# A change to a kernel

A Trainium2 kernel in raw Bass. Each change is traced through the code before it is run; then its result is given, and at the end why.

## The inputs

From the reference program:

~~~python
kernel_name = 'mk_macaron_d1_jaxref_r4_b3d023'
~~~

The reference program's inputs, by name, type and shape:

~~~text
L0_attn_x: float32 [2, 4096, 256]
L0_attn_Wk: float32 [256, 256]
L0_attn_bk: float32 [256]
L0_attn_Wv: float32 [256, 256]
L0_attn_bv: float32 [256]
L0_attn_ln_g: float32 [256]
L0_attn_ln_b: float32 [256]
L0_attn_Wo: float32 [256, 256]
L0_attn_bo: float32 [256]
L0_ffn_W_r: float32 [256, 256]
L0_ffn_W_k: float32 [256, 256]
L0_ffn_W_v: float32 [256, 256]
L0_ffn_mu_r: float32 [256]
L0_ffn_mu_k: float32 [256]
~~~

## The kernel

This version passes the check below. Parts that the changes do not touch are left out, as marked.

~~~python
from contextlib import ExitStack
import concourse.bass as bass
from concourse import mybir
F32 = mybir.dt.float32
F32R = mybir.dt.float32r
BF16 = mybir.dt.bfloat16
I32 = mybir.dt.int32
ALU = mybir.AluOpType
ACT = mybir.ActivationFunctionType
P = 128
LN_EPS = 1e-5
NORM_EPS = 1e-12
STAT = 6
def need(engine, semaphore, count):
    if isinstance(count, int) and count <= 0:
        return
    engine.wait_ge(semaphore, count)
def rounds(engine, n, before, peel, body):
    def has(done, left):
        return lambda b, d: b + d >= -2 * done and b + d < 2 * (left + 1)
    for done in range(before):
        body(done, has(done, peel))
    with engine.Fori(before, n - peel) as j:
        body(j, has(before, peel))
    for left in reversed(range(peel)):
        body(n - 1 - left, has(n, left))
def at(j, b, d):
    return j + (b + d) // 2, (b + d) % 2
def macaron(nc, x, w_kv, w_o, w_r, w_k, w_v, columns, out):
    B, L, D = x.shape
    FC = D // P
    NT = L // P
    Q = D // 4
    CT = 4
    CW = CT * P
    NJ = NT // CT
    NP = NT // 2
    NS = B * NJ
    MS = B * NP
    assert B == 2 and D == 2 * P and L % CW == 0
    with ExitStack() as ctx:
        def sb(name, shape, dt=F32):
            return ctx.enter_context(nc.sbuf_tensor(name, shape, dt))
        def sem(name):
            return ctx.enter_context(nc.semaphore(name))
# ... lines 46 to 55 left out
        bias = cols[:, 4 * FC:]
# ... lines 57 to 59 left out
        bias3 = sb("bias3", [P, 3 * D], BF16)
        ones = sb("ones", [P, P], BF16)
        ident = sb("ident", [P, P])
        upto = sb("upto", [P, P])
        after = sb("after", [P, P])
        zeros = sb("zeros", [P, D])
        pos = sb("pos", [P, NT], I32)
        eps4 = sb("eps4", [P, NP, 4])
        minus_half = sb("minus_half", [P, CT])
        minus_one = sb("minus_one", [P, CT])
        eps_tile = sb("eps_tile", [P, CT])
        spare = sb("spare", [P, 1])
# ... lines 72 to 87 left out
        kact = sb("kact", [P, FC, CW])
        gating_buffers = sb("gating_buffers", [P, 2, CT * D])
        gate, gated = (gating_buffers[:, i, :].rearrange("p (t n) -> p t n", n=D) for i in range(2))
        n_st = sb("n_st", [P, 2, 4, STAT])
        n_mv = sb("n_mv", [P, 2, 4, 2])
        n_var = sb("n_var", [P, 2, 4])
        n_std = sb("n_std", [P, 2, 4])
        n_rstd = sb("n_rstd", [P, 2, 4])
        n_shift = sb("n_shift", [P, 2, 4])
        n_gain = sb("n_gain", [P, 2, 2])
        m_xn = sb("m_xn", [P, 2, D])
        m_xnT = sb("m_xnT", [P, FC, 2 * P])
        ksq = sb("ksq", [P, 2, D])
# ... lines 101 to 109 left out
        ret = sb("ret", [P, 2, 2, D])
        normed = sb("normed", [P, 2, D])
        normedT = sb("normedT", [P, FC, 2 * P])
        bank = [ctx.enter_context(nc.psum_tensor(f"bank{i}", [P, 2, 512], F32)) for i in range(4)]
# ... lines 114 to 118 left out
        o_bank = bank[0][:, 1, :].rearrange("p (t n) -> p t n", t=2)
# ... lines 120 to 123 left out
        def tiles(tile, n):
            return res[:, bass.ds(tile * D, n * D)].rearrange("p (t n) -> p t n", n=D)
# ... lines 126 to 136 left out
        mem_ready = sem("mem_ready")
# ... lines 138 to 142 left out
        FFN_SEMS = ["st_done", "stats_done", "var_done", "rstd_done", "shift_done", "xn_done", "T_done", "carry_done", "xnT_done",
                    "diff_done", "xk_done", "xkhi_done", "xklo_done", "xr_done", "xrhi_done", "xrlo_done", "k_done",
                    "relu_done", "kact_done", "r_done", "gate_done", "v_done", "gated_done", "res_done"]
        ffn_sems = [{n: sem(f"f{i}_{n}") for n in FFN_SEMS} for i in range(2)]
        MEM_SEMS = ["st_done", "st_ret_done", "mv_done", "var_done", "std_done", "rstd_done", "scales_done", "xn_done", "T_done", "xnT_done",
                    "res_done", "K_done", "V_done", "ksq_done", "khalf_done", "ksum_done", "knorm_done", "kmax_done",
                    "kinv_done", "khat_done", "normed_done", "nT_done", "normedT_done", "O_done", "x_done"]
        m = {n: sem(f"m_{n}") for n in MEM_SEMS}
        def for_tiles(name):
            return [sem(f"m_{name}{i}_done") for i in range(2)]
        bprod_done, bhalf_done, bound_done = for_tiles("bprod"), for_tiles("bhalf"), for_tiles("bound")
        rprod_done, rhalf_done, ret_done = for_tiles("rprod"), for_tiles("rhalf"), for_tiles("ret")
        upto_done, after_done = for_tiles("upto"), for_tiles("after")
        def capped(count):
            return min(count, MS) if isinstance(count, int) else count
        def x_ready(engine, stage, b, j):
            if stage == 0:
                engine.wait_ge(x_in[b], 16 * (j + 1))
# ... lines 161 to 232 left out
            done = ffn_sems[1]["res_done"]
# ... lines 234 to 247 left out
        def _(dve):
# ... lines 249 to 262 left out
            def prepare_memory():
# ... lines 264 to 271 left out
                                        ALU.subtract).then_inc(bias_lines_ready, 1)
                for f in range(FC):
                    nc.vector.tensor_scalar(wo[:, f, :], wo[:, f, :], lng[:, f:f + 1], None, ALU.mult)
                nc.vector.tensor_scalar(eps4[:, :, 0:2], pos[:, :].rearrange("p (j i) -> p j i", i=2), LN_EPS, None, ALU.mult)
                nc.vector.memset(eps4[:, :, 2:4], LN_EPS).then_inc(mem_ready, 1)
            def ffn(stage):
                e = ffn_sems[stage]
                xT_ps = transpose_banks[stage]
# ... lines 280 to 317 left out
                def own_wait(s):
                    need(dve, e["shift_done"], s - 1)
                    dve.wait_ge(e["st_done"], s + 1)
                    nc.vector.memset(spare[:, :], 0.0)
                def stats_of(j, b):
                    stats(j, b)
                    own_wait(2 * j + b)
                    aggregate(j, b)
                def first_mix(meanwhile):
                    difference(0, 0)
                    mix_key(0, 0, 0)
                    mix_key(0, 0, 1)
                    meanwhile()
                    mix_receptance(0, 0, 0)
                    mix_receptance(0, 0, 1)
                    key_low(dve, nc.vector, e, 0, 0)
# ... lines 334 to 350 left out
                            mix_receptance(nj, nb, 1)
                        if has(b, 4):
                            stats_of(j + 2, b)
                def steps():
                    rounds(dve, NJ, 1, 2, body)
                def last_gating():
                    gating(NJ - 1, 1)
                def last_blocks():
                    dve.wait_ge(e["gate_done"], NS)
                    dve.wait_ge(e["res_done"], NS - 1)
                    for h in range(2):
                        span = slice(h * CT // 2, (h + 1) * CT // 2)
                        dve.wait_ge(e["v_done"], 2 * (NS - 1) + h + 1)
                        nc.vector.tensor_tensor(gated[:, span, :], v_tok[:, span, :], gate[:, span, :],
                                                ALU.mult).then_inc(e["gated_done"], 1)
                        dve.wait_ge(e["gated_done"], NS + h)
                        t = tiles(2 * NT - CT + h * CT // 2, CT // 2)
                        nc.vector.tensor_tensor(t, t, gated[:, span, :], ALU.add).then_inc(last_done, 1)
                return stats_of, first_mix, steps, last_gating, last_blocks
            def mem():
                def ln_stats_res(r, ret_at, res_at):
                    if res_at is not None:
                        jj, q = res_at
                        need(dve, m["res_done"], capped(r - 1))
                        t = tiles(q * NT + jj * 2, 2)
                        for i in range(2):
                            nc.vector.bn_stats(n_st[:, q, 2 + i, :], t[:, i, :]).then_inc(m["st_done"], 1)
                def ln_stats_ret(r, ret_at, res_at):
                    if ret_at is not None:
                        need(dve, m["res_done"], capped(r - 1))
                        need(dve, m["normed_done"], r - 5)
                        pj, q = ret_at
                        for i in range(2):
                            dve.wait_ge(ret_done[i], r - 3)
                            nc.vector.bn_stats(n_st[:, q, i, :], ret[:, q, i, :]).then_inc(m["st_ret_done"], 1)
                def own_stats(r, ret_at, res_at):
                    if res_at is not None:
                        dve.wait_ge(m["st_done"], 2 * (r + 1))
                    if ret_at is not None:
                        dve.wait_ge(m["st_ret_done"], 2 * (r - 3))
                def ln_span(ret_at, res_at):
                    return (ret_at or res_at)[1], (0 if ret_at is not None else 2), (4 if res_at is not None else 2)
                def ln_moments(r, ret_at, res_at):
                    q, lo, hi = ln_span(ret_at, res_at)
                    for i in range(lo, hi):
                        last = nc.vector.bn_aggr(n_mv[:, q, i, :], n_st[:, q, i, :])
                    last.then_inc(m["mv_done"], 1)
                def ln_variance(r, ret_at, res_at):
                    q, lo, hi = ln_span(ret_at, res_at)
                    dve.wait_ge(m["mv_done"], r + 1)
                    pj = ret_at[0] if ret_at is not None else 0
                    nc.vector.tensor_tensor(n_var[:, q, lo:hi], n_mv[:, q, lo:hi, 1],
                                            eps4[:, bass.ds(pj, 1), lo:hi].rearrange("p j i -> p (j i)"), ALU.add).then_inc(m["var_done"], 1)
                def ln_inverse(r, ret_at, res_at):
                    q, lo, hi = ln_span(ret_at, res_at)
                    dve.wait_ge(m["std_done"], r + 1)
                    nc.vector.reciprocal(n_rstd[:, q, lo:hi], n_std[:, q, lo:hi]).then_inc(m["rstd_done"], 1)
                def ln_scales(r, ret_at, res_at):
                    q, lo, hi = ln_span(ret_at, res_at)
                    dve.wait_ge(m["rstd_done"], r + 1)
                    if res_at is not None:
                        nc.vector.tensor_scalar(n_gain[:, q, :], n_rstd[:, q, 2:4], 1.0, None, ALU.add)
                    nc.vector.scalar_tensor_tensor(n_shift[:, q, lo:hi], n_mv[:, q, lo:hi, 0], -1.0, n_rstd[:, q, lo:hi],
                                                   ALU.mult, ALU.mult).then_inc(m["scales_done"], 1)
                def ln_all(r, ret_at, res_at):
                    for step in (ln_moments, ln_variance, ln_inverse, ln_scales):
                        step(r, ret_at, res_at)
                def key_max(j, b):
                    dve.wait_ge(m["knorm_done"], 2 * j + b + 1)
                    nc.vector.tensor_scalar(knorm[:, :, :], knorm[:, :, :], NORM_EPS, None, ALU.max).then_inc(m["kmax_done"], 1)
                def key_inverse(j, b):
                    s = 2 * j + b
                    dve.wait_ge(m["kmax_done"], s + 1)
                    need(dve, m["khat_done"], s)
                    nc.vector.reciprocal(kinv[:, :, :], knorm[:, :, :]).then_inc(m["kinv_done"], 1)
# ... lines 426 to 439 left out
                def bind(j, b, i):
                    s = 2 * j + b
                    dve.wait_ge(m["khat_done"], s + 1)
                    dve.wait_ge(m["V_done"], s + 1)
                    need(dve, bound_done[i], s)
                    all_products(bprod, b, i, values[b][:, i, :], bprod_done[i])
                def retrieve(j, b, i):
                    s = 2 * j + b
                    need(dve, ret_done[i], s)
                    dve.wait_ge(upto_done[i], s + 1)
                    all_products(rprod, b, i, memory[b], rprod_done[i])
                def first_layernorms(start, end):
                    dve.wait_ge(ffn_sems[0]["res_done"], B)
                    for r in range(start, end):
                        where = None, (r // 2, r % 2)
                        ln_stats_res(r, *where)
                        own_stats(r, *where)
                        ln_all(r, *where)
                def first_bind():
                    key_max(0, 0)
                    key_inverse(0, 0)
                    key_unit(0, 0)
                    bind(0, 0, 0)
                    bind(0, 0, 1)
                    key_max(0, 1)
                    key_inverse(0, 1)
                    dve.wait_ge(ffn_sems[0]["res_done"], NS)
                def body(j, has, start_last):
                    for b in range(2):
                        s = 2 * j + b
                        if not has(b, 1):
                            start_last()
                        where = at(j, b, -1) if has(b, -1) else None, at(j, b, 3) if has(b, 3) else None
                        if has(b, 1):
                            key_unit(*at(j, b, 1))
                        ln_stats_res(s + 3, *where)
                        if has(b, 1):
                            bind(*at(j, b, 1), 0)
                        retrieve(j, b, 0)
                        ln_stats_ret(s + 3, *where)
                        own_stats(s + 3, *where)
                        if has(b, 1):
                            bind(*at(j, b, 1), 1)
                        ln_moments(s + 3, *where)
                        ret_halves(nc.vector, j, b, 0)
                        ln_variance(s + 3, *where)
                        ret_total(nc.vector, j, b, 0)
                        ln_inverse(s + 3, *where)
                        if has(b, 2):
                            key_max(j + 1, b)
                        retrieve(j, b, 1)
                        ln_scales(s + 3, *where)
                        if has(b, 2):
                            key_inverse(j + 1, b)
                def steps(start_last):
                    rounds(dve, NP, 2, 2, lambda j, has: body(j, has, start_last))
                def last_layernorm():
                    where = (NP - 1, 1), None
                    ln_stats_ret(MS + 3, *where)
                    own_stats(MS + 3, *where)
                    ln_all(MS + 3, *where)
                return first_layernorms, first_bind, steps, last_layernorm
            stats_of, first_mix, ffn_steps, last_gating, _ = ffn(0)
            first_layernorms, first_bind, mem_steps, last_layernorm = mem()
            nc.vector.memset(ones[:, :], 1.0)
            stats_of(0, 0)
            split_weights_high()
# ... lines 507 to 509 left out
            split_weights_low(1, 2)
            stats_of(1, 0)
            ffn_steps()
            first_layernorms(0, 1)
            last_gating()
            first_layernorms(1, 3)
            first_bind()
            stats_of, first_mix, ffn_steps, _, last_blocks = ffn(1)
            def first_stats():
                stats_of(0, 0)
                stats_of(0, 1)
            mem_steps(first_stats)
            first_mix(last_layernorm)
            stats_of(1, 0)
            ffn_steps()
            last_blocks()
        @block.scalar
        def _(act):
            tables = 0
            def load_table(function):
                nonlocal tables
                need(act, table_loaded, tables)
                nc.scalar.activation(spare_act[:, :], eps_tile[:, 0:1], function).then_inc(table_loaded, 1)
                tables += 1
            def ffn(stage):
# ... lines 535 to 537 left out
                def evict_xT(j, b, first):
                    s = 2 * j + b
                    act.wait_ge(e["T_done"], s + 1)
                    need(act, e["diff_done"], s - 1)
                    if not first:
                        nc.scalar.copy(xnT[:, b, :, 0:1], xnT[:, b, :, CW:CW + 1]).then_inc(e["carry_done"], 1)
                        act.wait_ge(e["carry_done"], s - 1)
                    nc.scalar.copy(xnT[:, b, :, 1:CW + 1], xT_ps).then_inc(e["xnT_done"], 1)
                def normalize(j, b):
                    s = 2 * j + b
                    act.wait_ge(e["shift_done"], s + 1)
                    need(act, e["T_done"], s - 1)
                    t = tiles(b * NT + j * CT, CT)
                    for i in range(CT):
                        last = nc.scalar.activation(xn[:, b, i, :], t[:, i, :], ACT.Identity, bias=shift[:, b, i:i + 1],
                                                    scale=rstd[:, b, i:i + 1])
                    last.then_inc(e["xn_done"], 1)
# ... lines 555 to 574 left out
                def first_block(before_key, after_key):
                    evict_xT(0, 0, True)
                    normalize(0, 1)
                    before_key()
                    key_high(0, 0)
                    after_key()
                    receptance_high(0, 0)
                    evict_xT(0, 1, True)
                    if stage == 1:
                        load_table(ACT.Sigmoid)
                def body(j, has):
                    for b in range(2):
# ... lines 587 to 597 left out
                        if has(b, 2):
                            evict_xT(j + 1, b, False)
                def steps():
                    rounds(act, NJ, 1, 2, body)
                return normalize, first_block, steps
            def mem():
                def std(r, q, lo, hi):
                    act.wait_ge(m["var_done"], r + 1)
                    nc.scalar.activation(n_std[:, q, lo:hi], n_var[:, q, lo:hi], ACT.Sqrt).then_inc(m["std_done"], 1)
                def normalize(j, b):
                    s = 2 * j + b
                    act.wait_ge(m["scales_done"], s + 1)
                    need(act, m["T_done"], s)
                    t = tiles(b * NT + j * 2, 2)
                    for i in range(2):
                        last = nc.scalar.activation(m_xn[:, i, :], t[:, i, :], ACT.Identity, bias=n_shift[:, b, 2 + i:3 + i],
                                                    scale=n_rstd[:, b, 2 + i:3 + i])
                    last.then_inc(m["xn_done"], 1)
                def add_normalized(j, b):
                    t = tiles(b * NT + j * 2, 2)
                    for i in range(2):
                        last = nc.scalar.activation(t[:, i, :], t[:, i, :], ACT.Identity, bias=n_shift[:, b, 2 + i:3 + i],
                                                    scale=n_gain[:, b, i:i + 1])
                    last.then_inc(m["res_done"], 1)
                def evict_xT(j, b):
                    s = 2 * j + b
                    act.wait_ge(m["T_done"], s + 1)
                    need(act, m["V_done"], s)
                    nc.scalar.copy(m_xnT[:, :, :], t_bank).then_inc(m["xnT_done"], 1)
                def key_square(j, b):
                    s = 2 * j + b
                    act.wait_ge(m["K_done"], s + 1)
                    need(act, m["ksum_done"], s)
                    nc.scalar.activation(ksq[:, :, :], keys, ACT.Square).then_inc(m["ksq_done"], 1)
                def key_norm(j, b):
                    s = 2 * j + b
                    act.wait_ge(m["ksum_done"], s + 1)
                    need(act, m["kinv_done"], s)
                    nc.scalar.activation(knorm[:, :, :], ksum[:, :, 0:Q], ACT.Sqrt).then_inc(m["knorm_done"], 1)
                def ret_normalize(j, b):
                    s = 2 * j + b
                    act.wait_ge(m["scales_done"], s + 5)
                    need(act, m["nT_done"], s)
                    for i in range(2):
                        last = nc.scalar.activation(normed[:, i, :], ret[:, b, i, :], ACT.Identity, bias=n_shift[:, b, i:i + 1],
                                                    scale=n_rstd[:, b, i:i + 1])
                    last.then_inc(m["normed_done"], 1)
                def store_x(j, b):
                    act.wait_ge(m["O_done"], 2 * j + b + 1)
                    nc.scalar.copy(tiles(b * NT + j * 2, 2), o_bank).then_inc(m["x_done"], 1)
                def evict_nT(j, b):
                    s = 2 * j + b
                    act.wait_ge(m["nT_done"], s + 1)
                    need(act, m["O_done"], s)
                    nc.scalar.copy(normedT[:, :, :], rt_bank).then_inc(m["normedT_done"], 1)
                def first_keys():
                    load_table(ACT.Sqrt)
                    std(0, 0, 2, 4)
                    normalize(0, 0)
                    evict_xT(0, 0)
                    add_normalized(0, 0)
                    std(1, 1, 2, 4)
                    normalize(0, 1)
                    std(2, 0, 2, 4)
                    key_square(0, 0)
                    evict_xT(0, 1)
                    key_norm(0, 0)
                    add_normalized(0, 1)
                    key_square(0, 1)
                    key_norm(0, 1)
                    normalize(1, 0)
                def body(j, has):
                    for b in range(2):
                        ahead, behind = has(b, 2), has(b, -2)
                        if behind:
                            ret_normalize(j - 1, b)
                        if ahead:
                            evict_xT(j + 1, b)
                        if behind:
                            evict_nT(j - 1, b)
                        if has(b, -3):
                            store_x(*at(j, b, -3))
                        if ahead:
                            add_normalized(j + 1, b)
                            key_square(j + 1, b)
                        std(2 * j + b + 3, 1 - b, 0 if has(b, -1) else 2, 4 if has(b, 3) else 2)
                        if ahead:
                            key_norm(j + 1, b)
                        if has(b, 3):
                            normalize(*at(j, b, 3))
                def steps():
                    rounds(act, NP, 2, 2, body)
                def last_but_one():
                    store_x(NP - 2, 1)
                    evict_nT(NP - 1, 0)
                def last_layernorm():
                    std(MS + 3, 1, 0, 2)
                    ret_normalize(NP - 1, 1)
                    store_x(NP - 1, 0)
                    evict_nT(NP - 1, 1)
                def last_store():
                    store_x(NP - 1, 1)
                return first_keys, ret_normalize, steps, last_but_one, last_layernorm, last_store
            act.wait_ge(consts_pool, POOL_CONSTS)
            load_table(ACT.Sigmoid)
            normalize, first_block, ffn_steps = ffn(0)
            first_keys, ret_normalize, mem_steps, last_but_one, last_layernorm, last_store = mem()
            normalize(0, 0)
            first_block(lambda: None, lambda: None)
            act.wait_ge(bias_rows_ready, 1)
# ... lines 708 to 713 left out
            ret_normalize(NP - 1, 0)
            act.wait_ge(shift_zeroed, 1)
            first_block(last_but_one, last_layernorm)
            last_store()
            ffn_steps()
        @block.gpsimd
        def _(pool):
# ... lines 721 to 748 left out
                    nc.gpsimd.tensor_tensor(rstd[:, b, :], mv[:, b, :, 1], eps_tile[:, :], ALU.add).then_inc(e["var_done"], 1)
                    pool.wait_ge(e["var_done"], s + 1)
                    nc.gpsimd.tensor_tensor(rstd[:, b, :], rstd[:, b, :], minus_half[:, :], ALU.pow).then_inc(e["rstd_done"], 1)
# ... lines 752 to 762 left out
                    nc.gpsimd.tensor_tensor(t, t, gated, ALU.add).then_inc(e["res_done"], 1)
                def first_block():
                    receptance_low(0, 0)
                    inverse_std(1, 0)
                def body(j, has):
                    for b in range(2):
                        if has(b, 3):
                            inverse_std(*at(j, b, 3))
                        if has(b, -1):
                            residual(*at(j, b, -1))
                        if has(b, 1):
                            key_low(pool, nc.gpsimd, e, *at(j, b, 1))
                            receptance_low(*at(j, b, 1))
                def steps():
                    rounds(pool, NJ, 1, 2, body)
                    if stage == 0:
                        residual(NJ - 1, 1)
# ... lines 780 to 818 left out
        def _(pe):
# ... lines 820 to 840 left out
            def ffn(stage):
# ... lines 842 to 844 left out
                def transposes(j, b):
                    s = 2 * j + b
                    pe.wait_ge(e["xn_done"], s + 1)
                    need(pe, e["xnT_done"], s)
                    need(pe, e["xr_done"], FC * s)
                    for f in range(FC):
                        for i in range(CT):
                            last = nc.tensor.transpose(xT_ps[:, f, i * P:(i + 1) * P], xn[:, b, i, f * P:(f + 1) * P], ident[:, :])
                    last.then_inc(e["T_done"], 1)
# ... lines 854 to 882 left out
                def body(j, has):
                    for b in range(2):
# ... lines 885 to 888 left out
                        if stage == 1 and first:
                            pe.wait_ge(m["x_done"], MS)
                        receptance(j, b)
                        if stage == 0 and first:
                            pe.wait_ge(bias_rows_ready, 2)
                        value(j, b)
                        if has(b, 2):
                            transposes(j + 1, b)
                def steps():
                    rounds(pe, NJ, 1, 2, body)
                return transposes, steps
            def mem(ffn_transposes):
                def transposes(j, b):
                    s = 2 * j + b
                    pe.wait_ge(m["xn_done"], s + 1)
                    need(pe, m["xnT_done"], s)
                    for f in range(FC):
                        for i in range(2):
                            last = nc.tensor.transpose(t_bank[:, f, i * P:(i + 1) * P], m_xn[:, i, f * P:(f + 1) * P], ident[:, :])
                    last.then_inc(m["T_done"], 1)
# ... lines 909 to 942 left out
                def output(j, b):
                    s = 2 * j + b
                    pe.wait_ge(m["normedT_done"], s + 1)
                    pe.wait_ge(m["res_done"], s + 1)
                    t = tiles(b * NT + j * 2, 2)
                    need(pe, m["x_done"], s)
                    for i in range(2):
                        for f in range(FC):
                            nc.tensor.matmul(o_bank[:, i, :], normedT[:, f, i * P:(i + 1) * P], wo[:, f, :],
                                             start=f == 0, stop=False)
                        nc.tensor.matmul(o_bank[:, i, :], ones[:, :], bias3[:, 2 * D:], start=False, stop=False)
                        last = nc.tensor.matmul(o_bank[:, i, :], ident[:, :], t[:, i, :], start=False, stop=True)
                    last.then_inc(m["O_done"], 1)
                pe.wait_ge(wkv_in, 16)
                pe.wait_ge(mem_ready, 1)
                pe.wait_ge(ffn_sems[0]["kact_done"], FC * NS)
                for b in range(2):
# ... lines 960 to 1003 left out
POOL_CONSTS = 2
def kernel(L0_attn_x, L0_attn_Wk, L0_attn_bk, L0_attn_Wv, L0_attn_bv, L0_attn_ln_g, L0_attn_ln_b, L0_attn_Wo, L0_attn_bo,
# ... lines 1006 to 1026 left out
    args = [nc.dram_tensor(name, a.shape, mybir.dt.from_np(a.dtype), kind="ExternalInput").ap() for name, a in arrays.items()]
    out = nc.dram_tensor("out", arrays["x"].shape, F32, kind="ExternalOutput").ap()
# ... lines 1029 to 1032 left out
~~~

## The check

Each version is built for the chip and then run in the instruction-level simulator with its race detector on. The run must end, and the outputs must be finite and agree with the reference within bounds. A version can fail by a data race, a semaphore race, a deadlock, NaN or inf, wrong values, a read of memory that it has not written, or a refusal by the build. The simulator fills memory that was never written with NaN and refuses most reads of bytes that still belong to an earlier tile.

## Change 1, to the kernel above

~~~diff
--- before.py
+++ after.py
@@ -64,7 +64,7 @@
         after = sb("after", [P, P])
         zeros = sb("zeros", [P, D])
         pos = sb("pos", [P, NT], I32)
-        eps4 = sb("eps4", [P, NP, 4])
+        eps_pos = sb("eps_pos", [P, NT])
         minus_half = sb("minus_half", [P, CT])
         minus_one = sb("minus_one", [P, CT])
         eps_tile = sb("eps_tile", [P, CT])
@@ -88,13 +88,20 @@
         kact = sb("kact", [P, FC, CW])
         gating_buffers = sb("gating_buffers", [P, 2, CT * D])
         gate, gated = (gating_buffers[:, i, :].rearrange("p (t n) -> p t n", n=D) for i in range(2))
-        n_st = sb("n_st", [P, 2, 4, STAT])
-        n_mv = sb("n_mv", [P, 2, 4, 2])
-        n_var = sb("n_var", [P, 2, 4])
-        n_std = sb("n_std", [P, 2, 4])
-        n_rstd = sb("n_rstd", [P, 2, 4])
-        n_shift = sb("n_shift", [P, 2, 4])
-        n_gain = sb("n_gain", [P, 2, 2])
+        x_st = sb("x_st", [P, CT, STAT])
+        x_mv = sb("x_mv", [P, CT, 2])
+        x_moments = sb("x_moments", [P, B, NT, 2])
+        x_var = sb("x_var", [P, B, NT])
+        x_std = sb("x_std", [P, B, NT])
+        x_rstd = sb("x_rstd", [P, B, NT])
+        x_shift = sb("x_shift", [P, B, NT])
+        x_gain = sb("x_gain", [P, B, NT])
+        n_st = sb("n_st", [P, 2, 2, STAT])
+        n_mv = sb("n_mv", [P, 2, 2, 2])
+        n_var = sb("n_var", [P, 2, 2])
+        n_std = sb("n_std", [P, 2, 2])
+        n_rstd = sb("n_rstd", [P, 2, 2])
+        n_shift = sb("n_shift", [P, 2, 2])
         m_xn = sb("m_xn", [P, 2, D])
         m_xnT = sb("m_xnT", [P, FC, 2 * P])
         ksq = sb("ksq", [P, 2, D])
@@ -144,7 +151,7 @@
                     "diff_done", "xk_done", "xkhi_done", "xklo_done", "xr_done", "xrhi_done", "xrlo_done", "k_done",
                     "relu_done", "kact_done", "r_done", "gate_done", "v_done", "gated_done", "res_done"]
         ffn_sems = [{n: sem(f"f{i}_{n}") for n in FFN_SEMS} for i in range(2)]
-        MEM_SEMS = ["st_done", "st_ret_done", "mv_done", "var_done", "std_done", "rstd_done", "scales_done", "xn_done", "T_done", "xnT_done",
+        MEM_SEMS = ["x_st_done", "x_mv_done", "x_moments_done", "x_var_done", "x_std_done", "x_rstd_done", "x_scales_done", "st_done", "mv_done", "var_done", "std_done", "rstd_done", "scales_done", "xn_done", "T_done", "xnT_done",
                     "res_done", "K_done", "V_done", "ksq_done", "khalf_done", "ksum_done", "knorm_done", "kmax_done",
                     "kinv_done", "khat_done", "normed_done", "nT_done", "normedT_done", "O_done", "x_done"]
         m = {n: sem(f"m_{n}") for n in MEM_SEMS}
@@ -153,8 +160,6 @@
         bprod_done, bhalf_done, bound_done = for_tiles("bprod"), for_tiles("bhalf"), for_tiles("bound")
         rprod_done, rhalf_done, ret_done = for_tiles("rprod"), for_tiles("rhalf"), for_tiles("ret")
         upto_done, after_done = for_tiles("upto"), for_tiles("after")
-        def capped(count):
-            return min(count, MS) if isinstance(count, int) else count
         def x_ready(engine, stage, b, j):
             if stage == 0:
                 engine.wait_ge(x_in[b], 16 * (j + 1))
@@ -272,8 +277,7 @@
                                         ALU.subtract).then_inc(bias_lines_ready, 1)
                 for f in range(FC):
                     nc.vector.tensor_scalar(wo[:, f, :], wo[:, f, :], lng[:, f:f + 1], None, ALU.mult)
-                nc.vector.tensor_scalar(eps4[:, :, 0:2], pos[:, :].rearrange("p (j i) -> p j i", i=2), LN_EPS, None, ALU.mult)
-                nc.vector.memset(eps4[:, :, 2:4], LN_EPS).then_inc(mem_ready, 1)
+                nc.vector.tensor_scalar(eps_pos[:, :], pos[:, :], LN_EPS, None, ALU.mult).then_inc(mem_ready, 1)
             def ffn(stage):
                 e = ffn_sems[stage]
                 xT_ps = transpose_banks[stage]
@@ -323,6 +327,20 @@
                     stats(j, b)
                     own_wait(2 * j + b)
                     aggregate(j, b)
+                def memory_stats(j, b):
+                    s = 2 * j + b
+                    dve.wait_ge(e["res_done"], s + 1)
+                    t = tiles(b * NT + j * CT, CT)
+                    for i in range(CT):
+                        last = nc.vector.bn_stats(x_st[:, i, :], t[:, i, :])
+                    last.then_inc(m["x_st_done"], 1)
+                    dve.wait_ge(m["x_st_done"], s + 1)
+                    nc.vector.memset(spare[:, :], 0.0)
+                    for i in range(CT):
+                        last = nc.vector.bn_aggr(x_mv[:, i, :], x_st[:, i, :])
+                    last.then_inc(m["x_mv_done"], 1)
+                    dve.wait_ge(m["x_mv_done"], s + 1)
+                    nc.vector.tensor_copy(x_moments[:, b, bass.ds(j * CT, CT), :], x_mv[:, :, :]).then_inc(m["x_moments_done"], 1)
                 def first_mix(meanwhile):
                     difference(0, 0)
                     mix_key(0, 0, 0)
@@ -351,6 +369,8 @@
                             mix_receptance(nj, nb, 1)
                         if has(b, 4):
                             stats_of(j + 2, b)
+                        if stage == 0 and has(b, -1):
+                            memory_stats(*at(j, b, -1))
                 def steps():
                     rounds(dve, NJ, 1, 2, body)
                 def last_gating():
@@ -366,55 +386,44 @@
                         dve.wait_ge(e["gated_done"], NS + h)
                         t = tiles(2 * NT - CT + h * CT // 2, CT // 2)
                         nc.vector.tensor_tensor(t, t, gated[:, span, :], ALU.add).then_inc(last_done, 1)
-                return stats_of, first_mix, steps, last_gating, last_blocks
+                return stats_of, memory_stats, first_mix, steps, last_gating, last_blocks
             def mem():
-                def ln_stats_res(r, ret_at, res_at):
-                    if res_at is not None:
-                        jj, q = res_at
-                        need(dve, m["res_done"], capped(r - 1))
-                        t = tiles(q * NT + jj * 2, 2)
-                        for i in range(2):
-                            nc.vector.bn_stats(n_st[:, q, 2 + i, :], t[:, i, :]).then_inc(m["st_done"], 1)
-                def ln_stats_ret(r, ret_at, res_at):
-                    if ret_at is not None:
-                        need(dve, m["res_done"], capped(r - 1))
-                        need(dve, m["normed_done"], r - 5)
-                        pj, q = ret_at
-                        for i in range(2):
-                            dve.wait_ge(ret_done[i], r - 3)
-                            nc.vector.bn_stats(n_st[:, q, i, :], ret[:, q, i, :]).then_inc(m["st_ret_done"], 1)
-                def own_stats(r, ret_at, res_at):
-                    if res_at is not None:
-                        dve.wait_ge(m["st_done"], 2 * (r + 1))
-                    if ret_at is not None:
-                        dve.wait_ge(m["st_ret_done"], 2 * (r - 3))
-                def ln_span(ret_at, res_at):
-                    return (ret_at or res_at)[1], (0 if ret_at is not None else 2), (4 if res_at is not None else 2)
-                def ln_moments(r, ret_at, res_at):
-                    q, lo, hi = ln_span(ret_at, res_at)
-                    for i in range(lo, hi):
-                        last = nc.vector.bn_aggr(n_mv[:, q, i, :], n_st[:, q, i, :])
+                def x_variance(n, first, end):
+                    dve.wait_ge(m["x_moments_done"], 2 * (end // CT))
+                    nc.vector.tensor_scalar(x_var[:, :, first:end], x_moments[:, :, first:end, 1], LN_EPS, None,
+                                            ALU.add).then_inc(m["x_var_done"], 1)
+                def x_scales(n, first, end):
+                    dve.wait_ge(m["x_std_done"], n + 1)
+                    nc.vector.reciprocal(x_rstd[:, :, first:end], x_std[:, :, first:end]).then_inc(m["x_rstd_done"], 1)
+                    dve.wait_ge(m["x_rstd_done"], n + 1)
+                    nc.vector.tensor_scalar(x_gain[:, :, first:end], x_rstd[:, :, first:end], 1.0, None, ALU.add)
+                    nc.vector.scalar_tensor_tensor(x_shift[:, :, first:end], x_moments[:, :, first:end, 0], -1.0,
+                                                   x_rstd[:, :, first:end], ALU.mult, ALU.mult).then_inc(m["x_scales_done"], 1)
+                def ln_stats(j, b):
+                    s = 2 * j + b
+                    need(dve, m["normed_done"], s - 1)
+                    for i in range(2):
+                        dve.wait_ge(ret_done[i], s + 1)
+                        nc.vector.bn_stats(n_st[:, b, i, :], ret[:, b, i, :]).then_inc(m["st_done"], 1)
+                def ln_moments(j, b):
+                    s = 2 * j + b
+                    for i in range(2):
+                        last = nc.vector.bn_aggr(n_mv[:, b, i, :], n_st[:, b, i, :])
                     last.then_inc(m["mv_done"], 1)
-                def ln_variance(r, ret_at, res_at):
-                    q, lo, hi = ln_span(ret_at, res_at)
-                    dve.wait_ge(m["mv_done"], r + 1)
-                    pj = ret_at[0] if ret_at is not None else 0
-                    nc.vector.tensor_tensor(n_var[:, q, lo:hi], n_mv[:, q, lo:hi, 1],
-                                            eps4[:, bass.ds(pj, 1), lo:hi].rearrange("p j i -> p (j i)"), ALU.add).then_inc(m["var_done"], 1)
-                def ln_inverse(r, ret_at, res_at):
-                    q, lo, hi = ln_span(ret_at, res_at)
-                    dve.wait_ge(m["std_done"], r + 1)
-                    nc.vector.reciprocal(n_rstd[:, q, lo:hi], n_std[:, q, lo:hi]).then_inc(m["rstd_done"], 1)
-                def ln_scales(r, ret_at, res_at):
-                    q, lo, hi = ln_span(ret_at, res_at)
-                    dve.wait_ge(m["rstd_done"], r + 1)
-                    if res_at is not None:
-                        nc.vector.tensor_scalar(n_gain[:, q, :], n_rstd[:, q, 2:4], 1.0, None, ALU.add)
-                    nc.vector.scalar_tensor_tensor(n_shift[:, q, lo:hi], n_mv[:, q, lo:hi, 0], -1.0, n_rstd[:, q, lo:hi],
+                def ln_variance(j, b):
+                    dve.wait_ge(m["mv_done"], 2 * j + b + 1)
+                    nc.vector.tensor_tensor(n_var[:, b, :], n_mv[:, b, :, 1], eps_pos[:, bass.ds(j * 2, 2)],
+                                            ALU.add).then_inc(m["var_done"], 1)
+                def ln_inverse(j, b):
+                    dve.wait_ge(m["std_done"], 2 * j + b + 1)
+                    nc.vector.reciprocal(n_rstd[:, b, :], n_std[:, b, :]).then_inc(m["rstd_done"], 1)
+                def ln_scales(j, b):
+                    dve.wait_ge(m["rstd_done"], 2 * j + b + 1)
+                    nc.vector.scalar_tensor_tensor(n_shift[:, b, :], n_mv[:, b, :, 0], -1.0, n_rstd[:, b, :],
                                                    ALU.mult, ALU.mult).then_inc(m["scales_done"], 1)
-                def ln_all(r, ret_at, res_at):
-                    for step in (ln_moments, ln_variance, ln_inverse, ln_scales):
-                        step(r, ret_at, res_at)
+                def own_stats(j, b):
+                    dve.wait_ge(m["st_done"], 2 * (2 * j + b) + 2)
+                    nc.vector.memset(spare[:, :], 0.0)
                 def key_max(j, b):
                     dve.wait_ge(m["knorm_done"], 2 * j + b + 1)
                     nc.vector.tensor_scalar(knorm[:, :, :], knorm[:, :, :], NORM_EPS, None, ALU.max).then_inc(m["kmax_done"], 1)
@@ -448,13 +457,6 @@
                     need(dve, ret_done[i], s)
                     dve.wait_ge(upto_done[i], s + 1)
                     all_products(rprod, b, i, memory[b], rprod_done[i])
-                def first_layernorms(start, end):
-                    dve.wait_ge(ffn_sems[0]["res_done"], B)
-                    for r in range(start, end):
-                        where = None, (r // 2, r % 2)
-                        ln_stats_res(r, *where)
-                        own_stats(r, *where)
-                        ln_all(r, *where)
                 def first_bind():
                     key_max(0, 0)
                     key_inverse(0, 0)
@@ -464,43 +466,59 @@
                     key_max(0, 1)
                     key_inverse(0, 1)
                     dve.wait_ge(ffn_sems[0]["res_done"], NS)
+                def store_x(j, b):
+                    s = 2 * j + b
+                    dve.wait_ge(m["O_done"], s + 1)
+                    dve.wait_ge(m["res_done"], s + 1)
+                    t = tiles(b * NT + j * 2, 2)
+                    nc.vector.tensor_tensor(t, o_bank, t, ALU.add).then_inc(m["x_done"], 1)
                 def body(j, has, start_last):
                     for b in range(2):
-                        s = 2 * j + b
+                        behind = has(b, -1)
                         if not has(b, 1):
                             start_last()
-                        where = at(j, b, -1) if has(b, -1) else None, at(j, b, 3) if has(b, 3) else None
                         if has(b, 1):
                             key_unit(*at(j, b, 1))
-                        ln_stats_res(s + 3, *where)
-                        if has(b, 1):
                             bind(*at(j, b, 1), 0)
                         retrieve(j, b, 0)
-                        ln_stats_ret(s + 3, *where)
-                        own_stats(s + 3, *where)
+                        if behind:
+                            ln_stats(*at(j, b, -1))
                         if has(b, 1):
                             bind(*at(j, b, 1), 1)
-                        ln_moments(s + 3, *where)
+                        if behind:
+                            own_stats(*at(j, b, -1))
+                            ln_moments(*at(j, b, -1))
                         ret_halves(nc.vector, j, b, 0)
-                        ln_variance(s + 3, *where)
+                        if behind:
+                            ln_variance(*at(j, b, -1))
                         ret_total(nc.vector, j, b, 0)
-                        ln_inverse(s + 3, *where)
+                        if has(b, -3):
+                            store_x(*at(j, b, -3))
+                        if behind:
+                            ln_inverse(*at(j, b, -1))
                         if has(b, 2):
                             key_max(j + 1, b)
                         retrieve(j, b, 1)
-                        ln_scales(s + 3, *where)
+                        if behind:
+                            ln_scales(*at(j, b, -1))
                         if has(b, 2):
                             key_inverse(j + 1, b)
                 def steps(start_last):
                     rounds(dve, NP, 2, 2, lambda j, has: body(j, has, start_last))
                 def last_layernorm():
-                    where = (NP - 1, 1), None
-                    ln_stats_ret(MS + 3, *where)
-                    own_stats(MS + 3, *where)
-                    ln_all(MS + 3, *where)
-                return first_layernorms, first_bind, steps, last_layernorm
-            stats_of, first_mix, ffn_steps, last_gating, _ = ffn(0)
-            first_layernorms, first_bind, mem_steps, last_layernorm = mem()
+                    store_x(NP - 2, 1)
+                    ln_stats(NP - 1, 1)
+                    own_stats(NP - 1, 1)
+                    ln_moments(NP - 1, 1)
+                    ln_variance(NP - 1, 1)
+                    ln_inverse(NP - 1, 1)
+                    ln_scales(NP - 1, 1)
+                    store_x(NP - 1, 0)
+                def last_store():
+                    store_x(NP - 1, 1)
+                return x_variance, x_scales, first_bind, steps, last_layernorm, last_store
+            stats_of, memory_stats, first_mix, ffn_steps, last_gating, _ = ffn(0)
+            x_variance, x_scales, first_bind, mem_steps, last_layernorm, last_store = mem()
             nc.vector.memset(ones[:, :], 1.0)
             stats_of(0, 0)
             split_weights_high()
@@ -510,16 +528,20 @@
             split_weights_low(1, 2)
             stats_of(1, 0)
             ffn_steps()
-            first_layernorms(0, 1)
+            x_variance(0, 0, NT - CT)
             last_gating()
-            first_layernorms(1, 3)
+            x_scales(0, 0, NT - CT)
+            memory_stats(NJ - 1, 1)
+            x_variance(1, NT - CT, NT)
             first_bind()
-            stats_of, first_mix, ffn_steps, _, last_blocks = ffn(1)
+            x_scales(1, NT - CT, NT)
+            stats_of, _, first_mix, ffn_steps, _, last_blocks = ffn(1)
             def first_stats():
                 stats_of(0, 0)
                 stats_of(0, 1)
             mem_steps(first_stats)
             first_mix(last_layernorm)
+            last_store()
             stats_of(1, 0)
             ffn_steps()
             last_blocks()
@@ -601,23 +623,25 @@
                     rounds(act, NJ, 1, 2, body)
                 return normalize, first_block, steps
             def mem():
-                def std(r, q, lo, hi):
-                    act.wait_ge(m["var_done"], r + 1)
-                    nc.scalar.activation(n_std[:, q, lo:hi], n_var[:, q, lo:hi], ACT.Sqrt).then_inc(m["std_done"], 1)
+                def x_std_of(n, first, end):
+                    act.wait_ge(m["x_var_done"], n + 1)
+                    nc.scalar.activation(x_std[:, :, first:end], x_var[:, :, first:end], ACT.Sqrt).then_inc(m["x_std_done"], 1)
+                def std(j, b):
+                    act.wait_ge(m["var_done"], 2 * j + b + 1)
+                    nc.scalar.activation(n_std[:, b, :], n_var[:, b, :], ACT.Sqrt).then_inc(m["std_done"], 1)
                 def normalize(j, b):
                     s = 2 * j + b
-                    act.wait_ge(m["scales_done"], s + 1)
                     need(act, m["T_done"], s)
                     t = tiles(b * NT + j * 2, 2)
                     for i in range(2):
-                        last = nc.scalar.activation(m_xn[:, i, :], t[:, i, :], ACT.Identity, bias=n_shift[:, b, 2 + i:3 + i],
-                                                    scale=n_rstd[:, b, 2 + i:3 + i])
+                        last = nc.scalar.activation(m_xn[:, i, :], t[:, i, :], ACT.Identity, bias=x_shift[:, b, bass.ds(j * 2 + i, 1)],
+                                                    scale=x_rstd[:, b, bass.ds(j * 2 + i, 1)])
                     last.then_inc(m["xn_done"], 1)
                 def add_normalized(j, b):
                     t = tiles(b * NT + j * 2, 2)
                     for i in range(2):
-                        last = nc.scalar.activation(t[:, i, :], t[:, i, :], ACT.Identity, bias=n_shift[:, b, 2 + i:3 + i],
-                                                    scale=n_gain[:, b, i:i + 1])
+                        last = nc.scalar.activation(t[:, i, :], t[:, i, :], ACT.Identity, bias=x_shift[:, b, bass.ds(j * 2 + i, 1)],
+                                                    scale=x_gain[:, b, bass.ds(j * 2 + i, 1)])
                     last.then_inc(m["res_done"], 1)
                 def evict_xT(j, b):
                     s = 2 * j + b
@@ -636,15 +660,12 @@
                     nc.scalar.activation(knorm[:, :, :], ksum[:, :, 0:Q], ACT.Sqrt).then_inc(m["knorm_done"], 1)
                 def ret_normalize(j, b):
                     s = 2 * j + b
-                    act.wait_ge(m["scales_done"], s + 5)
+                    act.wait_ge(m["scales_done"], s + 1)
                     need(act, m["nT_done"], s)
                     for i in range(2):
                         last = nc.scalar.activation(normed[:, i, :], ret[:, b, i, :], ACT.Identity, bias=n_shift[:, b, i:i + 1],
                                                     scale=n_rstd[:, b, i:i + 1])
                     last.then_inc(m["normed_done"], 1)
-                def store_x(j, b):
-                    act.wait_ge(m["O_done"], 2 * j + b + 1)
-                    nc.scalar.copy(tiles(b * NT + j * 2, 2), o_bank).then_inc(m["x_done"], 1)
                 def evict_nT(j, b):
                     s = 2 * j + b
                     act.wait_ge(m["nT_done"], s + 1)
@@ -652,13 +673,12 @@
                     nc.scalar.copy(normedT[:, :, :], rt_bank).then_inc(m["normedT_done"], 1)
                 def first_keys():
                     load_table(ACT.Sqrt)
-                    std(0, 0, 2, 4)
+                    x_std_of(0, 0, NT - CT)
+                    act.wait_ge(m["x_scales_done"], 1)
                     normalize(0, 0)
                     evict_xT(0, 0)
                     add_normalized(0, 0)
-                    std(1, 1, 2, 4)
                     normalize(0, 1)
-                    std(2, 0, 2, 4)
                     key_square(0, 0)
                     evict_xT(0, 1)
                     key_norm(0, 0)
@@ -666,6 +686,8 @@
                     key_square(0, 1)
                     key_norm(0, 1)
                     normalize(1, 0)
+                    x_std_of(1, NT - CT, NT)
+                    act.wait_ge(m["x_scales_done"], 2)
                 def body(j, has):
                     for b in range(2):
                         ahead, behind = has(b, 2), has(b, -2)
@@ -675,12 +697,11 @@
                             evict_xT(j + 1, b)
                         if behind:
                             evict_nT(j - 1, b)
-                        if has(b, -3):
-                            store_x(*at(j, b, -3))
                         if ahead:
                             add_normalized(j + 1, b)
                             key_square(j + 1, b)
-                        std(2 * j + b + 3, 1 - b, 0 if has(b, -1) else 2, 4 if has(b, 3) else 2)
+                        if has(b, -1):
+                            std(*at(j, b, -1))
                         if ahead:
                             key_norm(j + 1, b)
                         if has(b, 3):
@@ -688,20 +709,16 @@
                 def steps():
                     rounds(act, NP, 2, 2, body)
                 def last_but_one():
-                    store_x(NP - 2, 1)
                     evict_nT(NP - 1, 0)
                 def last_layernorm():
-                    std(MS + 3, 1, 0, 2)
+                    std(NP - 1, 1)
                     ret_normalize(NP - 1, 1)
-                    store_x(NP - 1, 0)
                     evict_nT(NP - 1, 1)
-                def last_store():
-                    store_x(NP - 1, 1)
-                return first_keys, ret_normalize, steps, last_but_one, last_layernorm, last_store
+                return first_keys, ret_normalize, steps, last_but_one, last_layernorm
             act.wait_ge(consts_pool, POOL_CONSTS)
             load_table(ACT.Sigmoid)
             normalize, first_block, ffn_steps = ffn(0)
-            first_keys, ret_normalize, mem_steps, last_but_one, last_layernorm, last_store = mem()
+            first_keys, ret_normalize, mem_steps, last_but_one, last_layernorm = mem()
             normalize(0, 0)
             first_block(lambda: None, lambda: None)
             act.wait_ge(bias_rows_ready, 1)
@@ -714,7 +731,6 @@
             ret_normalize(NP - 1, 0)
             act.wait_ge(shift_zeroed, 1)
             first_block(last_but_one, last_layernorm)
-            last_store()
             ffn_steps()
         @block.gpsimd
         def _(pool):
@@ -889,11 +905,11 @@
                         if stage == 1 and first:
                             pe.wait_ge(m["x_done"], MS)
                         receptance(j, b)
+                        if has(b, 2):
+                            transposes(j + 1, b)
                         if stage == 0 and first:
                             pe.wait_ge(bias_rows_ready, 2)
                         value(j, b)
-                        if has(b, 2):
-                            transposes(j + 1, b)
                 def steps():
                     rounds(pe, NJ, 1, 2, body)
                 return transposes, steps
@@ -943,15 +959,12 @@
                 def output(j, b):
                     s = 2 * j + b
                     pe.wait_ge(m["normedT_done"], s + 1)
-                    pe.wait_ge(m["res_done"], s + 1)
-                    t = tiles(b * NT + j * 2, 2)
                     need(pe, m["x_done"], s)
                     for i in range(2):
                         for f in range(FC):
                             nc.tensor.matmul(o_bank[:, i, :], normedT[:, f, i * P:(i + 1) * P], wo[:, f, :],
                                              start=f == 0, stop=False)
-                        nc.tensor.matmul(o_bank[:, i, :], ones[:, :], bias3[:, 2 * D:], start=False, stop=False)
-                        last = nc.tensor.matmul(o_bank[:, i, :], ident[:, :], t[:, i, :], start=False, stop=True)
+                        last = nc.tensor.matmul(o_bank[:, i, :], ones[:, :], bias3[:, 2 * D:], start=False, stop=True)
                     last.then_inc(m["O_done"], 1)
                 pe.wait_ge(wkv_in, 16)
                 pe.wait_ge(mem_ready, 1)
~~~

### Trace

1. Hunks in order.
- `eps4` becomes `eps_pos` [P, NT]. `n_*` shrink to two columns per batch. New `x_st`, `x_mv`, `x_moments`, `x_var`, `x_std`, `x_rstd`, `x_shift`, `x_gain`.
- `MEM_SEMS` gains seven `x_*` names and loses `st_ret_done`; `capped` goes.
- DVE stage 0 gets `memory_stats`. The x layernorm is split into `x_variance` and `x_scales`; the ret layernorm is renumbered s, was r = s+4.
- `store_x` moves from ACT to DVE and adds `t`.
- ACT: `x_std_of`, `std`, `normalize`, `add_normalized`, `first_keys` and the tail change.
- PE: ffn `transposes(j + 1, b)` goes before `value`. `output` drops the identity matmul and the `res_done` wait.

2. `memory_stats` in the loop. `rounds(dve, NJ, 1, 2, body)` gives `has(b, -1)` false at s=0 and true from s=1, so blocks 0..NS-2 are handled in steps 1..NS-1, and `memory_stats(NJ - 1, 1)` does NS-1. Each waits `e["res_done"] >= s + 1`. At step t, DVE waits for residual t-1, which Pool issues in its own step t after `inverse_std` of t+3; `stats_of` for t+3 came in DVE step t-1. The position of `gating` in `body` is left out, but `last_gating` handles NS-1 after the loop, so the loop must gate block t-1 by step t. The printed lines show no cycle.

3. Hazards in `x_st` and `x_mv`. `bn_stats` to `bn_aggr` is closed by `x_st_done >= s + 1`, `bn_aggr` to `tensor_copy` by `x_mv_done >= s + 1`. The next `bn_stats` follows that wait. The next `bn_aggr` over `x_mv` follows a `res_done` wait reached through a later DVE gating, and the Trainium skill (PSUM page) calls the VectorE queue strict FIFO. Closed.

4. Counts for `x_variance`. Call 0 has end = NT-CT and waits for 2(NJ-1) = NS-2 increments. It reads blocks 0..NS-3 of both batches, exactly NS-2. Call 1 waits for NS. With one earlier round and two peeled ones NJ is at least 3, so NT-CT is at least 8 and `normalize(1, 0)`, tiles 2 and 3, is inside range 0. Later tiles follow `x_scales_done >= 2`.

5. Could DVE and ACT lock in the start? DVE: `x_variance(0)`, last gating, `x_scales(0)` waits `x_std_done` 1. ACT finishes its stage 0 loop, then `x_std_of(0)`, then waits `x_scales_done` 1. DVE next needs residual NS-1, already fed by `last_gating`; then `x_variance(1)`. `first_bind` needs `knorm_done` 1 and 2, both before ACT's `x_std_of(1)`. ACT's `key_norm(0, 1)` needs `kinv_done` 1, given by `key_inverse(0, 0)`. Then `x_std_of(1)` finds `x_var_done` 2, and DVE's `x_scales(1)` follows. No cycle.

6. Removed waits. ACT's `normalize` no longer waits `scales_done`, but each position has its own `x_shift`, `x_rstd` and `x_gain` bytes, ready under the two `x_scales_done` waits. The old `res_done` wait kept statistics from overwriting coefficients in use; nothing overwrites the new ones. Residual data reach ACT through `res_done`, `x_moments_done` in issue order, and `x_scales_done`.

7. Ret layernorm. For block k, `ln_stats` needs `normed_done >= k-1`, which frees `n_rstd[:, b]` and `n_shift[:, b]` of block k-2. The old r-5 with r = k+4 is the same number. `st_done` rises by 2 per block and `own_stats` waits 2k+2. `ret_normalize` waits `scales_done >= k+1`. `std` also waits k+1. All agree.

8. `eps_pos`. `bass.ds(j * 2, 2)` names the positions the old rearranged column j held. Writer: `prepare_memory`, with `mem_ready`. PE waits that before the keys, and DVE's later waits on `knorm_done` order it. The `wo` writes precede the same increment. Closed.

9. Operands. `store_x` has one PSUM input and one SBUF input, fp32, both [P, 2, D], and writes SBUF: legal on VectorE. The bias and scale slices with `bass.ds(..., 1)` are [P, 1]; the ScalarE page of the Trainium skill allows such pointer operands. It does not say anything against a register-held address there.

10. `store_x` races. `O_done >= s+1` orders the PSUM read, `res_done >= s+1` orders `t` after `add_normalized`. PE's next `output` needs `x_done >= s`. The accumulation now closes on the bias matmul with `stop=True`; DVE adds the residual, the same sum. Stage 1 reads on DVE come after enough stores: at step MS-1 `x_done` can reach MS-4, at least 8, against 4 for block (0,1).

11. Does the DVE store block its own loop? At step s it waits for output s-3 before `ln_inverse`. Previously ACT did `store_x` of s-3 before the `std` that `ln_inverse` awaited, so DVE was already held by that output at this point. No new cycle.

12. The tail. `last_layernorm` stores MS-3 (its old ACT store also preceded `std`), then runs the layernorm of MS-1, then stores MS-2. The last is new: DVE holds `mix_receptance(0, 0)` until output MS-2. That output needs `x_done` MS-2, just given, and `normedT_done` MS-1 from `last_but_one`, which precedes ACT's `std`. Could PE have ffn `transposes(0, 1)`, needing `xr_done` 2, ahead of output MS-2? PE's tail is left out; no printed line puts it there. `last_store` comes after `key_low`, and `evict_nT(NP - 1, 1)` needs only `O_done` MS-1 and its transposes, so output MS-1 follows. PE's `x_done >= MS` wait is then met.

13. Transposes before value. At step t, transposes t+2 need receptance mix t+1 (DVE step t), whose gating needs only value t-1. `xn_done` t+3 needs Pool's `inverse_std` from step t-1. For t=0, `inverse_std(1, 0)` is in `first_block`. Could the transpose bank alias the value bank? The old order waited only for `xn_done`, `xnT_done` and `xr_done` after `value`, which would not have protected `v_tok` from the transpose; so passing code implies separate banks.

14. Space and semaphores: a few NT-long fp32 rows and six more semaphores, small. Weighing: no printed line yields a fault. The riskiest new access is the DVE `store_x`, closed by `O_done` and `res_done`; its remaining risk is the hidden PE order in the tail. The forecast is a pass.

Verdict before the run: it passes the check (chance of passing: 77 in 100).

### Result

The version passed the check. It also gave the right result on a Trainium2 chip.

## Why change 1 passed

A near version failed with a data race:

~~~text
RaceCondition: Single-core race (core 0)
READ(x_moments) without proper synchronization with prior op WRITE(x_moments) which is DVE instruction #453, but this READ is only synchronized with DVE instructions through #452.
Prior Instruction I-777 : DVE TensorCopy wait:S[m_x_mv_done]>=16 out=[dt.float32@x_moments_set+120:[[128, 128], [1, 8]]] in=[dt.float32@x_mv_set:[[8, 128], [1, 8]]] 
[cut]
~~~

From that version to this one:

~~~diff
--- before.py
+++ after.py
@@ -152,5 +152,5 @@
                     "relu_done", "kact_done", "r_done", "gate_done", "v_done", "gated_done", "res_done"]
         ffn_sems = [{n: sem(f"f{i}_{n}") for n in FFN_SEMS} for i in range(2)]
-        MEM_SEMS = ["x_st_done", "x_mv_done", "x_var_done", "x_std_done", "x_rstd_done", "x_scales_done", "st_done", "mv_done", "var_done", "std_done", "rstd_done", "scales_done", "xn_done", "T_done", "xnT_done",
+        MEM_SEMS = ["x_st_done", "x_mv_done", "x_moments_done", "x_var_done", "x_std_done", "x_rstd_done", "x_scales_done", "st_done", "mv_done", "var_done", "std_done", "rstd_done", "scales_done", "xn_done", "T_done", "xnT_done",
                     "res_done", "K_done", "V_done", "ksq_done", "khalf_done", "ksum_done", "knorm_done", "kmax_done",
                     "kinv_done", "khat_done", "normed_done", "nT_done", "normedT_done", "O_done", "x_done"]
@@ -341,5 +341,5 @@
                     last.then_inc(m["x_mv_done"], 1)
                     dve.wait_ge(m["x_mv_done"], s + 1)
-                    nc.vector.tensor_copy(x_moments[:, b, bass.ds(j * CT, CT), :], x_mv[:, :, :])
+                    nc.vector.tensor_copy(x_moments[:, b, bass.ds(j * CT, CT), :], x_mv[:, :, :]).then_inc(m["x_moments_done"], 1)
                 def first_mix(meanwhile):
                     difference(0, 0)
@@ -390,4 +390,5 @@
             def mem():
                 def x_variance(n, first, end):
+                    dve.wait_ge(m["x_moments_done"], 2 * (end // CT))
                     nc.vector.tensor_scalar(x_var[:, :, first:end], x_moments[:, :, first:end, 1], LN_EPS, None,
                                             ALU.add).then_inc(m["x_var_done"], 1)
~~~

The easiest place to break was the same-engine hand-over of `x_moments`. `memory_stats` writes it with a `tensor_copy` on VectorE, and `x_variance` reads it with a `tensor_scalar` on VectorE. Queue order alone does not make that read safe: the Trainium skill's VectorE page states that the DRAIN does not make a same-engine read-after-write safe without a semaphore.

The lines that order it are `.then_inc(m["x_moments_done"], 1)` on the copy and `dve.wait_ge(m["x_moments_done"], 2 * (end // CT))` in `x_variance`. Call 0, with end NT-CT, waits for NS-2 copies, the blocks it reads; call 1 waits for all NS.

The near version has neither. Its message names I-777, the `tensor_copy` waiting `S[m_x_mv_done]>=16`, as the write, and a read synchronized only through DVE instruction #452 while the write is #453. A threshold of 16 is s = 15. The `@x_moments_set+120` output, 8 elements long, is positions 28 to 31 of batch 1 with NT = 32 (a row of 128 elements is B * NT * 2), so NS = 16 and this is `memory_stats(NJ - 1, 1)`. The next reader is `x_variance(1, NT - CT, NT)`; the message's cut leaves the reading instruction unnamed, so that pairing is likely. The rule comes from the message and the skill page.

The trace in hindsight. Step 4 decided it: it counted the `x_moments_done` waits. It did not say that a same-engine read needs them.

Step 3 holds in "reached through a later DVE gating": for the last `memory_stats(NJ - 1, 1)` that gating is `last_gating`, which lies between it and `memory_stats` of NS-2. For the blocks inside the loop the claim rests on left-out `gating` lines.

Steps 2, 12 and 13 also rest on left-out lines, namely the position of `gating`, PE's tail and the bank layout. Step 13 infers separate banks from the earlier version passing. The run settles these doubts for the simulator, and the correct chip result agrees.

To carry over. When a VectorE result is newly staged through a buffer and read by a later VectorE instruction, check that VectorE has passed, before the read, a wait that covers the last write of every block it reads, as the copy's increment and the `x_moments_done` count do here, or an explicit drain.
